# A change to a kernel

A Trainium2 kernel in raw Bass. Each change is traced through the code before it is run; then its result is given, and at the end why.

## The inputs

The reference program's inputs, by name, type and shape:

~~~text
x: float32 [16, 128, 1024]
ctx_4096: float32 [16, 128, 1024]
mask_SxS2_bk0: bool [128, 128]
L0_xattn_w_q: float32 [1024, 1024]
L0_xattn_w_k: float32 [256, 1024]
L0_xattn_w_v: float32 [256, 1024]
L0_xattn_w_out: float32 [1024, 1024]
L0_ffn_w12: float32 [2048, 1024]
L0_ffn_b12: float32 [2048]
L0_ffn_w3: float32 [1024, 1024]
L0_ffn_b3: float32 [1024]
~~~

## The kernel

This version passes the check below. Parts that the changes do not touch are left out, as marked.

~~~python
from contextlib import ExitStack
import concourse.bass as bass
from concourse import mybir
F32 = mybir.dt.float32
F16 = mybir.dt.float16
U32 = mybir.dt.uint32
U8 = mybir.dt.uint8
ALU = mybir.AluOpType
ACT = mybir.ActivationFunctionType
AX_X = mybir.AxisListType.X
RMAX = bass.bass_isa.ReduceOp.max
P = 128
D = 1024
KC = D // P
SEQ = 128
HEADS, GROUPS, DH = 32, 8, 32
HPG = HEADS // GROUPS
KV = GROUPS * DH
TOK = 16 * SEQ
U = 2
AB = U * SEQ
NB = TOK // AB
FB = 512
NF = TOK // FB
FT = FB // P
M = D
MC = M // P
HALF = 512
EPS = 1e-5
VW = DH + 2
EXPONENT = 0x7F800000
MASKED = -(2.0 ** 100)
XN_SCALE = 2.0 ** 8
W_SCALE = 2.0 ** 13
Q_FACTOR = 2.0 ** -15 * DH ** -0.5
KV_FACTOR = 2.0 ** -23
C_SCORE = 2.0 ** -9
C_OUT = 2.0 ** -16
C_HID = 2.0 ** -21
C_FFN = 2.0 ** -26
NDMA_STACK = 12
def xattn_ffn(nc, x, ctx_t, mask, wq_t, wk_t, wv_t, wo_t, w12_t, b12_t, w3_t, b3_row, out):
    x_blocks = x.rearrange("(b u p) d -> b p u d", b=NB, p=P)
    x1_dram = nc.dram_tensor("x1_scratch", (TOK, D), F32, kind="Internal").ap()
# ... lines 45 to 49 left out
    with ExitStack() as stack:
        def sb(name, shape, dt):
            return stack.enter_context(nc.sbuf_tensor(name, shape, dt))
        def sem(name):
            return stack.enter_context(nc.semaphore(name))
# ... lines 55 to 57 left out
        wstage = sb("wstage", [P, 4096], F32)
# ... lines 59 to 104 left out
        hid, o = carve(arena_work, o, 2 * MC * FB)
        hid = hid.rearrange("p (s c n) -> p s c n", s=2, c=MC)
# ... lines 107 to 111 left out
        gated = score[:, 0, :, :]
# ... lines 113 to 116 left out
        b12 = sb("b12", [P, 2 * MC], F32)
        b2_scaled = sb("b2_scaled", [P, MC], F32)
        NW = GROUPS + 2 + 4 + MC + 4
        CH_Q, CH_K, CH_V, CH_O = 0, GROUPS, GROUPS + 1, GROUPS + 2
        CH_12, CH_3 = CH_O + 4, CH_O + 4 + MC
        w_max = sb("w_max", [P, NW], F32)
        w_top = sb("w_top", [P, NW], F32)
        w_exp = sb("w_exp", [P, NW], F32)
        w_inv = sb("w_inv", [P, NW], F32)
        w_scale = sb("w_scale", [P, NW], F32)
        ctx_max = sb("ctx_max", [P, 1], F32)
        ctx_top = sb("ctx_top", [P, 1], F32)
        ctx_exp = sb("ctx_exp", [P, 1], F32)
# ... lines 130 to 132 left out
        out_base = sb("out_base", [P, 4], F32)
        c_score = sb("c_score", [P, GROUPS], F32)
        c_neg = sb("c_neg", [P, GROUPS], F32)
        c_out = sb("c_out", [P, 4], F32)
        ctx_exp_kept = sb("ctx_exp_kept", [P, 1], F32)
        c_hid = sb("c_hid", [P, MC], F32)
        c_hid_inv = sb("c_hid_inv", [P, MC], F32)
        hid_scale = sb("hid_scale", [P, MC], F32)
        c_ffn = sb("c_ffn", [P, 4], F32)
        bound = sb("bound", [P, 8], F32)
        row_max = sb("row_max", [P, 4, U * HPG], F32)
# ... lines 144 to 150 left out
        bank = [stack.enter_context(nc.psum_tensor(f"bank{i}", [P, HALF], F32)) for i in range(8)]
        B_SCORE, B_TURN, B_AV, B_ATTN_T, B_DENSE = bank[0:2], bank[2:4], bank[4], bank[5], bank[6:8]
        B_FFN = bank[4:8]
        B_XT = bank[0:4]
        s_mask, s_b12, s_b3 = sem("mask_loaded"), sem("b12_loaded"), sem("b3_loaded")
        s_wload = [sem(f"weights_loaded_{i}") for i in range(8)]
        s_wmax, s_wtop, s_wscale = sem("w_max_done"), sem("w_top_done"), sem("w_scale_done")
        s_whi, s_wready = sem("w_hi_done"), sem("w_ready")
        s_ident, s_vinit, s_maskadd = sem("ident_done"), sem("v_init_done"), sem("mask_add_done")
        s_xload, s_ctxload, s_xres = sem("x_loaded"), sem("ctx_loaded"), sem("x_res_loaded")
# ... lines 161 to 178 left out
        s_h, s_silu, s_gated, s_hhi, s_hid = sem("h_done"), sem("silu_done"), sem("gated_done"), sem("hid_hi_done"), sem("hid_ready")
        s_y, s_yread, s_out = sem("y_done"), sem("ffn_bank_read"), sem("out_stored")
        block = stack.enter_context(nc.Block())
        def dense0(t):
            return 0 if isinstance(t, int) and t == 0 else 16 * t - 4
        STEPS = GROUPS + 4
        def alone(engine):
            engine.sem_inc(s_alone, 1)
        chunks = []
# ... lines 188 to 199 left out
        last_user, w_arrival, loads = [None] * 8, [], [0] * 8
        for n, (_, _, slot, width, _, _) in enumerate(chunks):
# ... lines 202 to 206 left out
        def stage(n):
            _, _, slot, width, _, _ = chunks[n]
            if slot >= 4:
                return score[:, slot - 4, :, :].rearrange("p u n -> p (u n)")
            return wstage[:, slot * 1024:(slot + width) * 1024]
        W_OUT_AT = (CH_O, 4, {GROUPS - 1: 0, GROUPS + 1: 1, GROUPS + 3: 2}, (3, 4))
        W12_AT = (CH_12, MC, {GROUPS - 1: 0, GROUPS + 1: 1, GROUPS + 3: 2}, ())
        W12_AT_END = (CH_12, MC, {0: 3, 1: 4, 2: 5, 3: 6}, (7, 8))
        NO_SPLIT = (None, 0, {}, ())
        def rows_dst(t):
            if isinstance(t, int) and t >= NB:
                return yn[:, :, :, AB * (t - NB):AB * (t - NB) + AB]
            return xn
        @block.sync
        def _(sp):
            def load_chunk(n):
                if w_arrival[n][0]:
                    sp.wait_ge(s_wready, w_arrival[n][0])
                sp.dma_start(stage(n), chunks[n][1]).then_inc(s_wload[chunks[n][2]], 16)
# ... lines 226 to 241 left out
            def load_x(t):
                sp.wait_ge(s_xt, 4 * t)
                alone(sp)
                rows = at(x1_blocks, t - NB) if isinstance(t, int) and t >= NB else at(x_blocks, t)
                sp.dma_start(x_in, rows).then_inc(s_xload, 16)
            def store_x1(t):
                sp.wait_ge(s_dread, dense0(t + 1) if not (isinstance(t, int) and t == NB) else dense0(t) + 4)
                alone(sp)
                sp.dma_start(at(x1_blocks, t - 1), x_res).then_inc(s_x1, 16)
                if not (isinstance(t, int) and t == NB):
                    sp.wait_ge(s_x1, 16 * t)
                    alone(sp)
                    sp.dma_start(x_res, at(x_blocks, t)).then_inc(s_xres, 16)
            def iteration(t, early=(), late=(), tail=()):
                load_x(t + 1)
                for n in early:
                    load_chunk(n)
                for pair in range(GROUPS // 2):
                    sp.wait_ge(s_score, 16 * (t - 1) + 4 * pair + 4)
                    alone(sp)
                    stack_q(t, pair)
                    if pair == 2 and not (isinstance(t, int) and t == NB - 1):
                        load_ctx(t + 1)
                for n in late:
                    load_chunk(n)
                sp.wait_ge(s_score, 16 * t)
                alone(sp)
                stack_k(t)
                for n in tail:
                    load_chunk(n)
# ... lines 272 to 291 left out
            load_chunk(CH_O + 1)
            iteration(1, late=(CH_O + 2,), tail=(CH_O + 3,))
            store_x1(1)
            with sp.Fori(2, NB - 1) as t:
                iteration(t)
                store_x1(t)
            iteration(NB - 1, early=(CH_12, CH_12 + 1), late=(CH_12 + 2,), tail=(CH_12 + 3,))
            load_x(NB + 1)
            for n in range(CH_12 + 4, CH_3):
                load_chunk(n)
# ... lines 302 to 333 left out
        @block.gpsimd
        def _(pool):
            def top(n):
                pool.wait_ge(s_wmax, n + 1)
                pool.partition_all_reduce(w_top[:, chunks[n][0]:chunks[n][0] + 1],
                                          w_max[:, chunks[n][0]:chunks[n][0] + 1], P, RMAX).then_inc(s_wtop, 1)
            def root(n, r):
                pool.wait_ge(s_var, n + 1)
                pool.tensor_tensor(rstd[:, r:r + 1], var_scaled[:, r:r + 1], minus_half[:, :], ALU.pow)\
                    .then_inc(s_rstd, 1)
            def top_ctx(t):
                pool.wait_ge(s_ctxmax, t + 1)
                alone(pool)
                pool.partition_all_reduce(ctx_top[:, :], ctx_max[:, :], P, RMAX).then_inc(s_ctxtop, 1)
# ... lines 348 to 357 left out
                pool.tensor_tensor(ctx_in[:, cols], ctx_in[:, cols], spread, ALU.mult).then_inc(s_ctxhi, 1)
                pool.wait_ge(s_ctxhi, 8 * t + 2 * k + 2)
                pool.tensor_tensor(lo, ctx_in[:, cols], hi, ALU.subtract).then_inc(s_ctx, 1)
            def iteration(t, before=(), after=()):
                if not (isinstance(t, int) and t == NB):
                    top_ctx(t)
                    for k in range(4):
                        split_ctx(t, k)
                for n in before:
                    top(n)
                for u in range(U):
                    root(2 * t + 2 + u, u)
                for n in after:
                    top(n)
            pool.memset(ident[:, :], 0.0).then_inc(s_ident, 1)
            pool.wait_ge(s_ident, 1)
            pool.affine_select(out=ident[:, :], in_=ident[:, :], compare_op=ALU.not_equal, fill=1.0, base=0,
                               pattern=[[-1, P]], channel_multiplier=1).then_inc(s_ident, 1)
            pool.memset(v_aug, 0.0).then_inc(s_vinit, 1)
            pool.memset(minus_half[:, :], -0.5).then_inc(s_vinit, 1)
            pool.wait_ge(s_vinit, 2)
            pool.memset(v_aug[:, 0, :, :, DH:DH + 1], 1.0).then_inc(s_vinit, 1)
            for u in range(U):
                root(u, u)
# ... lines 382 to 387 left out
            top(CH_V)
            for u in range(U):
                root(2 + u, u)
            iteration(1, [CH_O], range(CH_O + 1, CH_12))
            with pool.Fori(2, NB - 1) as t:
                iteration(t)
            iteration(NB - 1, [CH_12], range(CH_12 + 1, CH_12 + 3))
            pool.wait_ge(s_bmax, 1)
            pool.partition_all_reduce(bound[:, 2:3], bound[:, 1:2], P, RMAX).then_inc(s_btop, 1)
            iteration(NB, range(CH_12 + 3, CH_3 - 1), [CH_3 - 1])
            pool.wait_ge(s_b3, 16)
            def ffn_block(f, prefetch):
                for u in range(FT):
                    if isinstance(f, int) and f == 0:
                        top(CH_3 + u)
                    if prefetch:
                        root(2 * NB + FT * (f + 1) + u, u % 2)
                pool.wait_ge(s_yres, 16 * f + 16)
                for u in range(FT):
                    ins = pool.tensor_tensor(y_res[:, u], y_res[:, u], b3_all, ALU.add)
                ins.then_inc(s_yresb, 1)
# ... lines 409 to 413 left out
        def _(act):
            w12_free = {CH_12: GROUPS, CH_12 + 4: GROUPS + 1, CH_12 + 5: GROUPS + 2, CH_12 + 6: GROUPS + 4}
            def high(n):
                c, _, _, _, hi, _ = chunks[n]
                act.wait_ge(s_wscale, n + 1)
                if n in w12_free:
                    act.wait_ge(s_dense, dense0(NB - 1) + w12_free[n])
                if n == CH_3:
                    act.wait_ge(s_dense, dense0(NB) + 4)
                act.activation(hi, stage(n).rearrange("p (c o) -> p c o", c=KC), ACT.Copy,
                               scale=w_scale[:, c:c + 1]).then_inc(s_whi, 1)
            def turned_hi(t):
                for q in range(4):
                    u, h = q // 2, q % 2
                    act.wait_ge(s_xt, 4 * t + q + 1)
                    if q == 0 and isinstance(t, int) and t == NB:
                        for r in range(2):
                            act.wait_ge(s_qst[r], 16 * NDMA_STACK * 2 * NB)
                        act.wait_ge(s_kst, 16 * NDMA_STACK * NB)
                    if q == 0 and not (isinstance(t, int) and t in (0, NB + 1)):
                        act.wait_ge(s_dense, dense0(t - 1) + GROUPS)
                    act.activation(rows_dst(t)[:, 0, 4 * h:4 * h + 4, P * u:P * u + P],
                                   B_XT[q][:, :].rearrange("p (c n) -> p c n", c=4), ACT.Copy).then_inc(s_xthi, 1)
            def q_hi(t, m):
                if m % 2 == 0:
                    if not (isinstance(t, int) and t == 0 and m < 4):
                        act.wait_ge(s_qst[(m // 2) % 2], 16 * NDMA_STACK * (2 * t + m // 4))
                act.wait_ge(s_dense, dense0(t) + m + 1)
                act.activation(q_part[:, (m // 2) % 2, 0, m % 2], B_DENSE[m % 2][:, 0:AB], ACT.Copy,
                               scale=Q_FACTOR).then_inc(s_dhi, 1)
            def k_hi(t, b):
                if b == 0 and not (isinstance(t, int) and t == 0):
                    act.wait_ge(s_kst, 16 * NDMA_STACK * t)
                act.wait_ge(s_dense, dense0(t) + GROUPS + b + 1)
                act.activation(k_part[:, 0, b], B_DENSE[b][:, 0:AB], ACT.Copy, scale=KV_FACTOR).then_inc(s_dhi, 1)
            def v_hi(t, u, attend):
                if u == 0 and attend:
                    act.wait_ge(s_av, 8 * t)
                act.wait_ge(s_dense, dense0(t) + GROUPS + 2 + u + 1)
                act.activation(v_aug[:, 0, u, :, 0:DH], B_DENSE[u][:, 0:KV].rearrange("p (g w) -> p g w", g=GROUPS),
                               ACT.Copy, scale=KV_FACTOR).then_inc(s_dhi, 1)
            def exps(a, m, u):
                act.wait_ge(s_neg, 8 * a + m + 1)
                for j in range(HPG):
                    s = score[:, m % 4, u, SEQ * j:SEQ * j + SEQ]
                    ins = act.activation(s, s, ACT.Exp, bias=neg_max[:, m % 4, HPG * u + j:HPG * u + j + 1],
                                         scale=c_score[:, m:m + 1])
                ins.then_inc(s_prob, 1)
            def prob_hi(a, m):
                for u in range(U):
                    if u == 0 and m >= 2:
                        act.wait_ge(s_av, 8 * a + m - 1)
                    act.wait_ge(s_pt, 16 * a + 2 * m + u + 1)
                    act.activation(prob_t[:, m % 2, 0, u], B_TURN[u][:, :], ACT.Copy).then_inc(s_pthi, 1)
            def attn_hi(t, m):
                a = t - 1
                act.wait_ge(s_ot, 8 * a + m + 1)
                if m == 0:
                    act.wait_ge(s_dense, dense0(t))
                act.activation(attn_t[:, 0, m], B_ATTN_T[:, 0:AB], ACT.Copy).then_inc(s_othi, 1)
            def iteration(t, project, attend, split=NO_SPLIT):
                a = t - 1
                first, count, at_step, at_end = split
                for s in range(STEPS):
                    if attend and 1 <= s <= GROUPS:
                        exps(a, s - 1, 0)
                    if attend and 2 <= s < GROUPS + 2:
                        prob_hi(a, s - 2)
                    if attend and 4 <= s:
                        attn_hi(t, s - 4)
                    if project and 1 <= s <= GROUPS:
                        q_hi(t, s - 1)
                    if attend and 1 <= s <= GROUPS:
                        exps(a, s - 1, 1)
                    if project and s in (GROUPS + 1, GROUPS + 2):
                        k_hi(t, s - GROUPS - 1)
                    if at_step.get(s):
                        high(first + at_step[s] - 1)
                if project:
                    v_hi(t, 0, attend)
                    v_hi(t, 1, attend)
                turned_hi(t + 1)
                for i in at_end:
                    high(first + i - 1)
            high(0)
            turned_hi(0)
            for m in range(GROUPS + 1):
                high(m + 1)
                if m:
                    q_hi(0, m - 1)
            for b in range(2):
                k_hi(0, b)
            act.wait_ge(s_vinit, 3)
            for u in range(U):
                v_hi(0, u, False)
            turned_hi(1)
            iteration(1, True, True, split=W_OUT_AT)
            with act.Fori(2, NB - 1) as t:
                iteration(t, True, True)
            iteration(NB - 1, True, True, split=W12_AT)
            iteration(NB, False, True, split=W12_AT_END)
            def y_hi(f):
                for q in range(8):
                    act.wait_ge(s_yt, 8 * (f - 1) + q + 1)
                    if q == 0:
                        act.wait_ge(s_h, 16 * f)
                    act.activation(yn[:, 0, 4 * (q % 2):4 * (q % 2) + 4, P * (q // 2):P * (q // 2) + P],
                                   B_XT[q % 4][:, :].rearrange("p (c n) -> p c n", c=4), ACT.Copy).then_inc(s_ythi, 1)
            def ffn_block(f, prefetch):
                for m in range(MC):
                    if isinstance(f, int) and f == 0 and 2 <= m < 6:
                        high(CH_3 + m - 2)
                    act.wait_ge(s_h, 16 * f + 2 * m + 1)
                    if m >= 2:
                        act.wait_ge(s_gated, 8 * f + m - 1)
                    act.activation(silu[:, m % 2], B_FFN[2 * (m % 2)][:, :], ACT.Silu, bias=b12[:, m:m + 1],
                                   scale=c_hid[:, m:m + 1]).then_inc(s_silu, 1)
                    act.wait_ge(s_gated, 8 * f + m + 1)
                    act.activation(hid[:, 0, m], gated[:, m % 2], ACT.Copy, scale=hid_scale[:, m:m + 1]).then_inc(s_hhi, 1)
                if prefetch:
                    y_hi(f + 1)
            act.wait_ge(s_const, 1)
# ... lines 536 to 637 left out
            def iteration(t, project, attend):
                a = t - 1
                for s in range(STEPS):
                    if not project and s < 4:
                        out_proj(t - 1, s, 12 + s)
                    if attend and s < GROUPS:
                        scores(t, s)
                    if attend and 2 <= s < GROUPS + 2:
                        turn_prob(a, s - 2)
                    if attend and 3 <= s < GROUPS + 3:
                        weigh(t, s - 3)
                    if attend and 4 <= s:
                        turn_attn(a, s - 4)
                    if project:
                        if s < GROUPS:
                            q_proj(t, s)
                        elif s < GROUPS + 2:
                            k_proj(t, s - GROUPS)
                        else:
                            v_proj(t, s - GROUPS - 2)
                turn_x(t + 1, attend)
                if not (isinstance(t, int) and t == NB - 1):
                    for q in range(4):
                        out_proj(t, q, 12 + q if project else q)
# ... lines 662 to 726 left out
        def _(dve):
            links = [0]
            def link(ins):
                ins.then_inc(s_chain, 1)
                links[0] += 1
                dve.wait_ge(s_chain, links[0])
            def chunk_max(n):
                c, slot = chunks[n][0], chunks[n][2]
                dve.wait_ge(s_wload[slot], w_arrival[n][1])
                dve.tensor_reduce(w_max[:, c:c + 1], stage(n), AX_X, ALU.max, apply_absolute_value=True)\
                   .then_inc(s_wmax, 1)
            def chunk_scale(n):
                c = slice(chunks[n][0], chunks[n][0] + 1)
                dve.wait_ge(s_wtop, n + 1)
                link(dve.tensor_scalar(w_top[:, c], w_top[:, c], 2.0 ** -100, None, ALU.max))
                link(dve.tensor_scalar(w_exp[:, c].bitcast(U32), w_top[:, c].bitcast(U32), EXPONENT, None,
                                       ALU.bitwise_and))
                link(dve.reciprocal(w_inv[:, c], w_exp[:, c]))
                dve.tensor_scalar(w_scale[:, c], w_inv[:, c], W_SCALE, None, ALU.mult).then_inc(s_wscale, 1)
            def chunk_lo(n):
                c, _, _, _, hi, lo = chunks[n]
                dve.wait_ge(s_whi, n + 1)
                dve.scalar_tensor_tensor(out=lo, in0=stage(n).rearrange("p (c o) -> p c o", c=KC),
                                         scalar=w_scale[:, c:c + 1], in1=hi,
                                         op0=ALU.mult, op1=ALU.subtract).then_inc(s_wready, 1)
            def row_stats(row_tile, n, r):
                for h in range(2):
                    ins = dve.bn_stats(stats[:, h, :], row_tile[:, HALF * h:HALF * h + HALF])
                ins.then_inc(s_stat, 1)
                dve.wait_ge(s_stat, 2 * n + 1)
                alone(dve)
                dve.bn_aggr(moments[:, r], stats[:, :, :].rearrange("p a b -> p (a b)")).then_inc(s_stat, 1)
                dve.wait_ge(s_stat, 2 * n + 2)
                dve.tensor_scalar(var_scaled[:, r:r + 1], moments[:, r, 1:2], EPS,
                                  XN_SCALE ** -2, ALU.add, ALU.mult).then_inc(s_var, 1)
            def normalise(row_tile, n, r):
                dve.wait_ge(s_rstd, n + 1)
                dve.tensor_scalar(row_tile, row_tile, moments[:, r, 0:1], rstd[:, r:r + 1],
                                  ALU.subtract, ALU.mult).then_inc(s_norm, 1)
            def turned_lo(t):
                for q in range(4):
                    u, h = q // 2, q % 2
                    dve.wait_ge(s_xthi, 4 * t + q + 1)
                    dst = (slice(None), slice(4 * h, 4 * h + 4), slice(P * u, P * u + P))
                    dve.tensor_tensor(rows_dst(t)[:, 1][dst], B_XT[q][:, :].rearrange("p (c n) -> p c n", c=4),
                                      rows_dst(t)[:, 0][dst], ALU.subtract).then_inc(s_xn, 1)
# ... lines 773 to 776 left out
            def q_lo(t, m):
                low(q_part[:, (m // 2) % 2, 1, m % 2], B_DENSE[m % 2][:, 0:AB], Q_FACTOR,
                    q_part[:, (m // 2) % 2, 0, m % 2], 12 * t + m + 1)
            def k_lo(t, b):
                low(k_part[:, 1, b], B_DENSE[b][:, 0:AB], KV_FACTOR, k_part[:, 0, b], 12 * t + GROUPS + b + 1)
            def v_lo(t, u):
                low(v_aug[:, 1, u, :, 0:DH], B_DENSE[u][:, 0:KV].rearrange("p (g w) -> p g w", g=GROUPS), KV_FACTOR,
                    v_aug[:, 0, u, :, 0:DH], 12 * t + GROUPS + 2 + u + 1)
# ... lines 785 to 814 left out
            def attn_lo(a, m):
                dve.wait_ge(s_othi, 8 * a + m + 1)
                dve.tensor_tensor(attn_t[:, 1, m], B_ATTN_T[:, 0:AB], attn_t[:, 0, m], ALU.subtract).then_inc(s_otread, 1)
            def ffn_factors():
                e12 = w_exp[:, CH_12:CH_12 + MC]
                link(dve.tensor_scalar(c_hid[:, :], e12, C_HID, None, ALU.mult))
                link(dve.reciprocal(c_hid_inv[:, :], c_hid[:, :]))
                link(dve.tensor_tensor(b2_scaled[:, :], b12[:, MC:2 * MC], c_hid_inv[:, :], ALU.mult))
                link(dve.tensor_reduce(bound[:, 0:1], e12, AX_X, ALU.max))
                link(dve.tensor_scalar(bound[:, 7:8], bound[:, 0:1], 2.0 ** 11, None, ALU.mult))
                dve.wait_ge(s_btop, 1)
                link(dve.tensor_tensor(bound[:, 3:4], bound[:, 7:8], bound[:, 2:3], ALU.add))
                link(dve.tensor_tensor(bound[:, 4:5], bound[:, 3:4], bound[:, 3:4], ALU.mult))
                link(dve.tensor_scalar(bound[:, 5:6].bitcast(U32), bound[:, 4:5].bitcast(U32), EXPONENT, None,
                                       ALU.bitwise_and))
                link(dve.reciprocal(bound[:, 6:7], bound[:, 5:6]))
                dve.tensor_scalar(hid_scale[:, :], c_hid[:, :], bound[:, 6:7], W_SCALE, ALU.mult, ALU.mult)\
                   .then_inc(s_const, 1)
            def output_scales(t):
                dve.tensor_scalar(c_out[:, :], out_base[:, :], ctx_exp_kept[:, 0:1], None, ALU.mult)\
                   .then_inc(s_cout, 1)
                dve.wait_ge(s_cout, t)
# ... lines 837 to 847 left out
            def block_scales(t):
                if isinstance(t, int) and t == NB:
                    dve.wait_ge(s_prob, 16 * (t - 1))
                else:
                    dve.wait_ge(s_dread, dense0(t))
                dve.tensor_scalar(c_score[:, :], score_base[:, :], ctx_exp[:, 0:1], None, ALU.mult)
                dve.tensor_scalar(c_neg[:, :], score_base[:, :], ctx_exp[:, 0:1], -1.0, ALU.mult, ALU.mult)
                dve.tensor_scalar(ctx_exp_kept[:, :], ctx_exp[:, :], 1.0, None, ALU.mult).then_inc(s_scales, 1)
                dve.wait_ge(s_scales, t)
            def ctx_max_of(t):
                dve.wait_ge(s_ctxload, 16 * t + 16)
                dve.tensor_reduce(ctx_max[:, :], ctx_in[:, :], AX_X, ALU.max, apply_absolute_value=True)\
                   .then_inc(s_ctxmax, 1)
# ... lines 861 to 867 left out
                dve.reciprocal(ctx_inv[:, :], ctx_exp[:, :]).then_inc(s_ctxstep, 1)
                dve.wait_ge(s_ctxstep, 3 * t + 3)
                dve.tensor_scalar(ctx_scale[:, :], ctx_inv[:, :], W_SCALE, None, ALU.mult).then_inc(s_ctxscale, 1)
            def position_scale(split, i):
                first, count, _, _ = split
                if i:
                    chunk_scale(first + i - 1)
            def position_split(split, i):
                first, count, _, _ = split
                if i:
                    chunk_lo(first + i - 1)
                if i is not None and i < count:
                    chunk_max(first + i)
            def iteration(t, project, attend, split=NO_SPLIT):
                a = t - 1
                at_step, at_end = split[2:]
                if not project:
                    output_scales(t - 1)
                if attend:
                    block_scales(t)
                for s in range(STEPS):
                    i = at_step.get(s)
                    if attend and s < GROUPS:
                        row_maxima(a, s)
                    if project and s == 1:
                        ctx_max_of(t)
                    if project and s == 2:
                        ctx_scale_of(t)
                    if not project and s < 4:
                        residual(t - 1, s, 12 + s)
                    if attend and 2 <= s < GROUPS + 2:
                        prob_lo(a, s - 2)
                    if attend and 3 <= s < GROUPS + 3:
                        divide(a, s - 3)
                    if attend and 4 <= s:
                        attn_lo(a, s - 4)
                    position_scale(split, i)
                    if project and 1 <= s <= GROUPS:
                        q_lo(t, s - 1)
                    if s in (GROUPS, GROUPS + 1):
                        if s == GROUPS:
                            dve.wait_ge(s_xload, 16 * t + 32)
                        row_stats(x_in[:, s - GROUPS], 2 * t + 2 + s - GROUPS, s - GROUPS)
                    if s in (GROUPS + 1, GROUPS + 2):
                        normalise(x_in[:, s - GROUPS - 1], 2 * t + 1 + s - GROUPS, s - GROUPS - 1)
                    if project and s in (GROUPS + 1, GROUPS + 2):
                        k_lo(t, s - GROUPS - 1)
                    position_split(split, i)
                if project:
                    v_lo(t, 0)
                    v_lo(t, 1)
                turned_lo(t + 1)
                for i in at_end:
                    position_scale(split, i)
                    position_split(split, i)
                if isinstance(t, int) and t == 1:
                    link(dve.tensor_scalar(out_base[:, :], w_exp[:, CH_O:CH_O + 4], w_exp[:, CH_V:CH_V + 1], C_OUT,
                                           ALU.mult, ALU.mult))
                if not project:
                    ffn_factors()
                if not (isinstance(t, int) and t == NB - 1):
                    output_scales(t)
                    for q in range(4):
                        residual(t, q, 12 + q if project else q)
            dve.wait_ge(s_xload, 16)
            for u in range(U):
                row_stats(x_in[:, u], u, u)
            for u in range(U):
                normalise(x_in[:, u], u, u)
            chunk_max(0)
            chunk_max(1)
            chunk_scale(0)
            turned_lo(0)
            for m in range(GROUPS + 2):
                if m + 2 < CH_O:
                    chunk_max(m + 2)
                if m == 2:
                    ctx_max_of(0)
                if m + 1 < CH_O:
# ... lines 947 to 963 left out
            for u in range(U):
                v_lo(0, u)
            turned_lo(1)
            iteration(1, True, True, split=W_OUT_AT)
            with dve.Fori(2, NB - 1) as t:
                iteration(t, True, True)
            iteration(NB - 1, True, True, split=W12_AT)
            dve.wait_ge(s_b12, 16)
            dve.tensor_reduce(bound[:, 1:2], b12[:, :], AX_X, ALU.max, apply_absolute_value=True).then_inc(s_bmax, 1)
            iteration(NB, False, True, split=W12_AT_END)
            def y_stats(f, u):
                if u == 0:
                    dve.wait_ge(s_yload, 16 * f)
                row_stats(y_in[:, u], 2 * NB + FT * f + u, u % 2)
# ... lines 978 to 985 left out
            def ffn_block(f, prefetch):
                start = isinstance(f, int) and f == 0
                for m in range(MC):
# ... lines 989 to 993 left out
                                             scalar=b2_scaled[:, m:m + 1], in1=silu[:, m % 2], op0=ALU.add,
                                             op1=ALU.mult).then_inc(s_gated, 1)
                    dve.wait_ge(s_hhi, 8 * f + m + 1)
                    dve.scalar_tensor_tensor(out=hid[:, 1, m], in0=gated[:, m % 2], scalar=hid_scale[:, m:m + 1],
                                             in1=hid[:, 0, m], op0=ALU.mult, op1=ALU.subtract).then_inc(s_hid, 1)
                    if start and 2 <= m < 6:
                        chunk_lo(CH_3 + m - 2)
# ... lines 1001 to 1004 left out
                    if start and 1 <= m < 5:
                        chunk_max(CH_3 + m - 1)
                if start:
                    dve.tensor_scalar(c_ffn[:, :], w_exp[:, CH_3:CH_3 + 4], bound[:, 5:6], C_FFN, ALU.mult, ALU.mult)\
                       .then_inc(s_const3, 1)
                    dve.wait_ge(s_const3, 1)
                if prefetch:
# ... lines 1012 to 1026 left out
_OUT = (16, 128, 1024)
def kernel(x, ctx_4096, mask_SxS2_bk0, L0_xattn_w_q, L0_xattn_w_k, L0_xattn_w_v, L0_xattn_w_out, L0_ffn_w12,
# ... lines 1029 to 1052 left out
    args = [nc.dram_tensor(name, a.shape, mybir.dt.from_np(a.dtype), kind="ExternalInput").ap()
            for name, a in arrays.items()]
    out = nc.dram_tensor("out", (TOK, D), F32, kind="ExternalOutput").ap()
# ... lines 1056 to 1059 left out
~~~

## The check

Each version is built for the chip and then run in the instruction-level simulator with its race detector on. The run must end, and the outputs must be finite and agree with the reference within bounds. A version can fail by a data race, a semaphore race, a deadlock, NaN or inf, wrong values, a read of memory that it has not written, or a refusal by the build. The simulator fills memory that was never written with NaN and refuses most reads of bytes that still belong to an earlier tile.

## Change 1, to the kernel above

~~~diff
--- before.py
+++ after.py
@@ -3,6 +3,7 @@
 from concourse import mybir
 F32 = mybir.dt.float32
 F16 = mybir.dt.float16
+BF16 = mybir.dt.bfloat16
 U32 = mybir.dt.uint32
 U8 = mybir.dt.uint8
 ALU = mybir.AluOpType
@@ -32,10 +33,10 @@
 MASKED = -(2.0 ** 100)
 XN_SCALE = 2.0 ** 8
 W_SCALE = 2.0 ** 13
-Q_FACTOR = 2.0 ** -15 * DH ** -0.5
-KV_FACTOR = 2.0 ** -23
-C_SCORE = 2.0 ** -9
-C_OUT = 2.0 ** -16
+Q_FACTOR = 2.0 ** -13 * DH ** -0.5
+KV_FACTOR = 2.0 ** -20
+C_SCORE = 2.0 ** -14
+C_OUT = 2.0 ** -19
 C_HID = 2.0 ** -21
 C_FFN = 2.0 ** -26
 NDMA_STACK = 12
@@ -117,13 +118,14 @@
         b12 = sb("b12", [P, 2 * MC], F32)
         b2_scaled = sb("b2_scaled", [P, MC], F32)
         NW = GROUPS + 2 + 4 + MC + 4
+        NSCALE = NW - (MC - 1)
         CH_Q, CH_K, CH_V, CH_O = 0, GROUPS, GROUPS + 1, GROUPS + 2
         CH_12, CH_3 = CH_O + 4, CH_O + 4 + MC
-        w_max = sb("w_max", [P, NW], F32)
-        w_top = sb("w_top", [P, NW], F32)
-        w_exp = sb("w_exp", [P, NW], F32)
-        w_inv = sb("w_inv", [P, NW], F32)
-        w_scale = sb("w_scale", [P, NW], F32)
+        w_max = sb("w_max", [P, NSCALE], F32)
+        w_top = sb("w_top", [P, NSCALE], F32)
+        w_exp = sb("w_exp", [P, NSCALE], F32)
+        w_inv = sb("w_inv", [P, NSCALE], F32)
+        w_scale = sb("w_scale", [P, NSCALE], F32)
         ctx_max = sb("ctx_max", [P, 1], F32)
         ctx_top = sb("ctx_top", [P, 1], F32)
         ctx_exp = sb("ctx_exp", [P, 1], F32)
@@ -135,9 +137,10 @@
         c_neg = sb("c_neg", [P, GROUPS], F32)
         c_out = sb("c_out", [P, 4], F32)
         ctx_exp_kept = sb("ctx_exp_kept", [P, 1], F32)
-        c_hid = sb("c_hid", [P, MC], F32)
-        c_hid_inv = sb("c_hid_inv", [P, MC], F32)
-        hid_scale = sb("hid_scale", [P, MC], F32)
+        w12_part = sb("w12_part", [P, 1], F32)
+        c_hid = sb("c_hid", [P, 1], F32)
+        c_hid_inv = sb("c_hid_inv", [P, 1], F32)
+        hid_scale = sb("hid_scale", [P, 1], F32)
         c_ffn = sb("c_ffn", [P, 4], F32)
         bound = sb("bound", [P, 8], F32)
         row_max = sb("row_max", [P, 4, U * HPG], F32)
@@ -154,6 +157,7 @@
         B_XT = bank[0:4]
         s_mask, s_b12, s_b3 = sem("mask_loaded"), sem("b12_loaded"), sem("b3_loaded")
         s_wload = [sem(f"weights_loaded_{i}") for i in range(8)]
+        s_wlook, s_w12max, s_w12init = sem("w12_looked_at"), sem("w12_max_step"), sem("w12_max_init")
         s_wmax, s_wtop, s_wscale = sem("w_max_done"), sem("w_top_done"), sem("w_scale_done")
         s_whi, s_wready = sem("w_hi_done"), sem("w_ready")
         s_ident, s_vinit, s_maskadd = sem("ident_done"), sem("v_init_done"), sem("mask_add_done")
@@ -209,10 +213,21 @@
             if slot >= 4:
                 return score[:, slot - 4, :, :].rearrange("p u n -> p (u n)")
             return wstage[:, slot * 1024:(slot + width) * 1024]
-        W_OUT_AT = (CH_O, 4, {GROUPS - 1: 0, GROUPS + 1: 1, GROUPS + 3: 2}, (3, 4))
-        W12_AT = (CH_12, MC, {GROUPS - 1: 0, GROUPS + 1: 1, GROUPS + 3: 2}, ())
-        W12_AT_END = (CH_12, MC, {0: 3, 1: 4, 2: 5, 3: 6}, (7, 8))
-        NO_SPLIT = (None, 0, {}, ())
+        def scale_of(n):
+            return n if n <= CH_12 else CH_12 if n < CH_3 else n - (MC - 1)
+        def col(n):
+            return slice(scale_of(n), scale_of(n) + 1)
+        W_OUT_AT = {GROUPS - 1: 0, GROUPS: 1, GROUPS + 1: 2, GROUPS + 2: 3, GROUPS + 3: 4}
+        W12_AT = {GROUPS + 1: CH_12, GROUPS + 2: CH_12 + 1, GROUPS + 3: CH_12 + 2, STEPS: CH_12 + 3}
+        W12_AT_END = {0: CH_12 + 4, 1: CH_12 + 5, 2: CH_12 + 6, 3: CH_12 + 7}
+        def split_in(t):
+            if isinstance(t, int) and t == 1:
+                return {s: CH_O + i - 1 for s, i in W_OUT_AT.items() if i}
+            if isinstance(t, int) and t == NB - 1:
+                return W12_AT
+            if isinstance(t, int) and t == NB:
+                return W12_AT_END
+            return {}
         def rows_dst(t):
             if isinstance(t, int) and t >= NB:
                 return yn[:, :, :, AB * (t - NB):AB * (t - NB) + AB]
@@ -292,9 +307,14 @@
             load_chunk(CH_O + 1)
             iteration(1, late=(CH_O + 2,), tail=(CH_O + 3,))
             store_x1(1)
+            sp.wait_ge(s_wready, CH_12)
             with sp.Fori(2, NB - 1) as t:
                 iteration(t)
+                sp.dma_start(wstage[:, :].rearrange("p (k n) -> p k n", k=2),
+                             w12_t[bass.ds((2 * t) % MC, 2)].rearrange("k p n -> p k n")).then_inc(s_wlook, 16)
                 store_x1(t)
+                sp.wait_ge(s_w12max, 2 * t - 3)
+                alone(sp)
             iteration(NB - 1, early=(CH_12, CH_12 + 1), late=(CH_12 + 2,), tail=(CH_12 + 3,))
             load_x(NB + 1)
             for n in range(CH_12 + 4, CH_3):
@@ -334,9 +354,8 @@
         @block.gpsimd
         def _(pool):
             def top(n):
-                pool.wait_ge(s_wmax, n + 1)
-                pool.partition_all_reduce(w_top[:, chunks[n][0]:chunks[n][0] + 1],
-                                          w_max[:, chunks[n][0]:chunks[n][0] + 1], P, RMAX).then_inc(s_wtop, 1)
+                pool.wait_ge(s_wmax, scale_of(n) + 1)
+                pool.partition_all_reduce(w_top[:, col(n)], w_max[:, col(n)], P, RMAX).then_inc(s_wtop, 1)
             def root(n, r):
                 pool.wait_ge(s_var, n + 1)
                 pool.tensor_tensor(rstd[:, r:r + 1], var_scaled[:, r:r + 1], minus_half[:, :], ALU.pow)\
@@ -358,16 +377,16 @@
                 pool.tensor_tensor(ctx_in[:, cols], ctx_in[:, cols], spread, ALU.mult).then_inc(s_ctxhi, 1)
                 pool.wait_ge(s_ctxhi, 8 * t + 2 * k + 2)
                 pool.tensor_tensor(lo, ctx_in[:, cols], hi, ALU.subtract).then_inc(s_ctx, 1)
-            def iteration(t, before=(), after=()):
+            def iteration(t, chunks_of=()):
                 if not (isinstance(t, int) and t == NB):
                     top_ctx(t)
                     for k in range(4):
                         split_ctx(t, k)
-                for n in before:
-                    top(n)
                 for u in range(U):
+                    if u < len(chunks_of):
+                        top(chunks_of[u])
                     root(2 * t + 2 + u, u)
-                for n in after:
+                for n in chunks_of[U:]:
                     top(n)
             pool.memset(ident[:, :], 0.0).then_inc(s_ident, 1)
             pool.wait_ge(s_ident, 1)
@@ -375,6 +394,7 @@
                                pattern=[[-1, P]], channel_multiplier=1).then_inc(s_ident, 1)
             pool.memset(v_aug, 0.0).then_inc(s_vinit, 1)
             pool.memset(minus_half[:, :], -0.5).then_inc(s_vinit, 1)
+            pool.memset(w_max[:, col(CH_12)], 0.0).then_inc(s_w12init, 1)
             pool.wait_ge(s_vinit, 2)
             pool.memset(v_aug[:, 0, :, :, DH:DH + 1], 1.0).then_inc(s_vinit, 1)
             for u in range(U):
@@ -388,13 +408,13 @@
             top(CH_V)
             for u in range(U):
                 root(2 + u, u)
-            iteration(1, [CH_O], range(CH_O + 1, CH_12))
+            iteration(1, range(CH_O, CH_12))
             with pool.Fori(2, NB - 1) as t:
                 iteration(t)
-            iteration(NB - 1, [CH_12], range(CH_12 + 1, CH_12 + 3))
+            iteration(NB - 1, [CH_12])
             pool.wait_ge(s_bmax, 1)
             pool.partition_all_reduce(bound[:, 2:3], bound[:, 1:2], P, RMAX).then_inc(s_btop, 1)
-            iteration(NB, range(CH_12 + 3, CH_3 - 1), [CH_3 - 1])
+            iteration(NB)
             pool.wait_ge(s_b3, 16)
             def ffn_block(f, prefetch):
                 for u in range(FT):
@@ -414,14 +434,20 @@
         def _(act):
             w12_free = {CH_12: GROUPS, CH_12 + 4: GROUPS + 1, CH_12 + 5: GROUPS + 2, CH_12 + 6: GROUPS + 4}
             def high(n):
-                c, _, _, _, hi, _ = chunks[n]
-                act.wait_ge(s_wscale, n + 1)
+                _, _, slot, _, hi, _ = chunks[n]
+                act.wait_ge(s_wload[slot], w_arrival[n][1])
+                act.wait_ge(s_wscale, scale_of(n) + 1)
                 if n in w12_free:
                     act.wait_ge(s_dense, dense0(NB - 1) + w12_free[n])
                 if n == CH_3:
                     act.wait_ge(s_dense, dense0(NB) + 4)
                 act.activation(hi, stage(n).rearrange("p (c o) -> p c o", c=KC), ACT.Copy,
-                               scale=w_scale[:, c:c + 1]).then_inc(s_whi, 1)
+                               scale=w_scale[:, col(n)]).then_inc(s_whi, 1)
+            def chunk_sum(n):
+                _, _, slot, _, hi, _ = chunks[n]
+                act.wait_ge(s_wload[slot], w_arrival[n][1])
+                act.activation(hi.bitcast(BF16), stage(n).rearrange("p (c o) -> p c o", c=KC), ACT.Abs,
+                               accum_out=w_max[:, col(n)]).then_inc(s_wmax, 1)
             def turned_hi(t):
                 for q in range(4):
                     u, h = q // 2, q % 2
@@ -471,14 +497,16 @@
                 if m == 0:
                     act.wait_ge(s_dense, dense0(t))
                 act.activation(attn_t[:, 0, m], B_ATTN_T[:, 0:AB], ACT.Copy).then_inc(s_othi, 1)
-            def iteration(t, project, attend, split=NO_SPLIT):
+            def iteration(t, project, attend):
                 a = t - 1
-                first, count, at_step, at_end = split
+                split = split_in(t)
                 for s in range(STEPS):
                     if attend and 1 <= s <= GROUPS:
                         exps(a, s - 1, 0)
                     if attend and 2 <= s < GROUPS + 2:
                         prob_hi(a, s - 2)
+                    if s in split:
+                        high(split[s])
                     if attend and 4 <= s:
                         attn_hi(t, s - 4)
                     if project and 1 <= s <= GROUPS:
@@ -487,19 +515,24 @@
                         exps(a, s - 1, 1)
                     if project and s in (GROUPS + 1, GROUPS + 2):
                         k_hi(t, s - GROUPS - 1)
-                    if at_step.get(s):
-                        high(first + at_step[s] - 1)
+                    if isinstance(t, int) and t == 1 and s in W_OUT_AT and W_OUT_AT[s] < 4:
+                        chunk_sum(CH_O + W_OUT_AT[s])
                 if project:
                     v_hi(t, 0, attend)
                     v_hi(t, 1, attend)
                 turned_hi(t + 1)
-                for i in at_end:
-                    high(first + i - 1)
+                if STEPS in split:
+                    high(split[STEPS])
+            chunk_sum(0)
+            chunk_sum(1)
             high(0)
             turned_hi(0)
-            for m in range(GROUPS + 1):
-                high(m + 1)
-                if m:
+            for m in range(GROUPS + 2):
+                if m + 2 < CH_O:
+                    chunk_sum(m + 2)
+                if m + 1 < CH_O:
+                    high(m + 1)
+                if 1 <= m <= GROUPS:
                     q_hi(0, m - 1)
             for b in range(2):
                 k_hi(0, b)
@@ -507,11 +540,11 @@
             for u in range(U):
                 v_hi(0, u, False)
             turned_hi(1)
-            iteration(1, True, True, split=W_OUT_AT)
+            iteration(1, True, True)
             with act.Fori(2, NB - 1) as t:
                 iteration(t, True, True)
-            iteration(NB - 1, True, True, split=W12_AT)
-            iteration(NB, False, True, split=W12_AT_END)
+            iteration(NB - 1, True, True)
+            iteration(NB, False, True)
             def y_hi(f):
                 for q in range(8):
                     act.wait_ge(s_yt, 8 * (f - 1) + q + 1)
@@ -527,9 +560,9 @@
                     if m >= 2:
                         act.wait_ge(s_gated, 8 * f + m - 1)
                     act.activation(silu[:, m % 2], B_FFN[2 * (m % 2)][:, :], ACT.Silu, bias=b12[:, m:m + 1],
-                                   scale=c_hid[:, m:m + 1]).then_inc(s_silu, 1)
+                                   scale=c_hid[:, 0:1]).then_inc(s_silu, 1)
                     act.wait_ge(s_gated, 8 * f + m + 1)
-                    act.activation(hid[:, 0, m], gated[:, m % 2], ACT.Copy, scale=hid_scale[:, m:m + 1]).then_inc(s_hhi, 1)
+                    act.activation(hid[:, 0, m], gated[:, m % 2], ACT.Copy, scale=hid_scale[:, 0:1]).then_inc(s_hhi, 1)
                 if prefetch:
                     y_hi(f + 1)
             act.wait_ge(s_const, 1)
@@ -731,23 +764,23 @@
                 links[0] += 1
                 dve.wait_ge(s_chain, links[0])
             def chunk_max(n):
-                c, slot = chunks[n][0], chunks[n][2]
+                slot = chunks[n][2]
                 dve.wait_ge(s_wload[slot], w_arrival[n][1])
-                dve.tensor_reduce(w_max[:, c:c + 1], stage(n), AX_X, ALU.max, apply_absolute_value=True)\
+                dve.tensor_reduce(w_max[:, col(n)], stage(n), AX_X, ALU.max, apply_absolute_value=True)\
                    .then_inc(s_wmax, 1)
             def chunk_scale(n):
-                c = slice(chunks[n][0], chunks[n][0] + 1)
-                dve.wait_ge(s_wtop, n + 1)
+                c = col(n)
+                dve.wait_ge(s_wtop, scale_of(n) + 1)
                 link(dve.tensor_scalar(w_top[:, c], w_top[:, c], 2.0 ** -100, None, ALU.max))
                 link(dve.tensor_scalar(w_exp[:, c].bitcast(U32), w_top[:, c].bitcast(U32), EXPONENT, None,
                                        ALU.bitwise_and))
                 link(dve.reciprocal(w_inv[:, c], w_exp[:, c]))
                 dve.tensor_scalar(w_scale[:, c], w_inv[:, c], W_SCALE, None, ALU.mult).then_inc(s_wscale, 1)
             def chunk_lo(n):
-                c, _, _, _, hi, lo = chunks[n]
+                _, _, _, _, hi, lo = chunks[n]
                 dve.wait_ge(s_whi, n + 1)
                 dve.scalar_tensor_tensor(out=lo, in0=stage(n).rearrange("p (c o) -> p c o", c=KC),
-                                         scalar=w_scale[:, c:c + 1], in1=hi,
+                                         scalar=w_scale[:, col(n)], in1=hi,
                                          op0=ALU.mult, op1=ALU.subtract).then_inc(s_wready, 1)
             def row_stats(row_tile, n, r):
                 for h in range(2):
@@ -816,12 +849,12 @@
                 dve.wait_ge(s_othi, 8 * a + m + 1)
                 dve.tensor_tensor(attn_t[:, 1, m], B_ATTN_T[:, 0:AB], attn_t[:, 0, m], ALU.subtract).then_inc(s_otread, 1)
             def ffn_factors():
-                e12 = w_exp[:, CH_12:CH_12 + MC]
+                e12 = w_exp[:, col(CH_12)]
                 link(dve.tensor_scalar(c_hid[:, :], e12, C_HID, None, ALU.mult))
                 link(dve.reciprocal(c_hid_inv[:, :], c_hid[:, :]))
-                link(dve.tensor_tensor(b2_scaled[:, :], b12[:, MC:2 * MC], c_hid_inv[:, :], ALU.mult))
-                link(dve.tensor_reduce(bound[:, 0:1], e12, AX_X, ALU.max))
-                link(dve.tensor_scalar(bound[:, 7:8], bound[:, 0:1], 2.0 ** 11, None, ALU.mult))
+                link(dve.tensor_tensor(b2_scaled[:, :], b12[:, MC:2 * MC], c_hid_inv[:, 0:1].broadcast_to([P, MC]),
+                                       ALU.mult))
+                link(dve.tensor_scalar(bound[:, 7:8], e12, 2.0 ** 11, None, ALU.mult))
                 dve.wait_ge(s_btop, 1)
                 link(dve.tensor_tensor(bound[:, 3:4], bound[:, 7:8], bound[:, 2:3], ALU.add))
                 link(dve.tensor_tensor(bound[:, 4:5], bound[:, 3:4], bound[:, 3:4], ALU.mult))
@@ -868,27 +901,28 @@
                 dve.reciprocal(ctx_inv[:, :], ctx_exp[:, :]).then_inc(s_ctxstep, 1)
                 dve.wait_ge(s_ctxstep, 3 * t + 3)
                 dve.tensor_scalar(ctx_scale[:, :], ctx_inv[:, :], W_SCALE, None, ALU.mult).then_inc(s_ctxscale, 1)
-            def position_scale(split, i):
-                first, count, _, _ = split
-                if i:
-                    chunk_scale(first + i - 1)
-            def position_split(split, i):
-                first, count, _, _ = split
-                if i:
-                    chunk_lo(first + i - 1)
-                if i is not None and i < count:
-                    chunk_max(first + i)
-            def iteration(t, project, attend, split=NO_SPLIT):
+            def look_at_w12(t):
+                dve.wait_ge(s_wlook, 16 * (t - 1))
+                dve.tensor_reduce(w12_part[:, :], wstage[:, :], AX_X, ALU.max, apply_absolute_value=True)\
+                   .then_inc(s_w12max, 1)
+                dve.wait_ge(s_w12max, 2 * t - 3)
+                top12 = w_max[:, col(CH_12)]
+                dve.tensor_tensor(top12, top12, w12_part[:, :], ALU.max).then_inc(s_w12max, 1)
+            def iteration(t, project, attend):
                 a = t - 1
-                at_step, at_end = split[2:]
+                split = split_in(t)
+                if isinstance(t, int) and t == NB - 1:
+                    dve.wait_ge(s_w12max, 2 * (NB - 3))
+                    dve.sem_inc(s_wmax, 1)
                 if not project:
                     output_scales(t - 1)
                 if attend:
                     block_scales(t)
                 for s in range(STEPS):
-                    i = at_step.get(s)
                     if attend and s < GROUPS:
                         row_maxima(a, s)
+                    if s in split and split[s] < CH_12:
+                        chunk_scale(split[s])
                     if project and s == 1:
                         ctx_max_of(t)
                     if project and s == 2:
@@ -901,7 +935,6 @@
                         divide(a, s - 3)
                     if attend and 4 <= s:
                         attn_lo(a, s - 4)
-                    position_scale(split, i)
                     if project and 1 <= s <= GROUPS:
                         q_lo(t, s - 1)
                     if s in (GROUPS, GROUPS + 1):
@@ -912,35 +945,35 @@
                         normalise(x_in[:, s - GROUPS - 1], 2 * t + 1 + s - GROUPS, s - GROUPS - 1)
                     if project and s in (GROUPS + 1, GROUPS + 2):
                         k_lo(t, s - GROUPS - 1)
-                    position_split(split, i)
+                    if s in split:
+                        chunk_lo(split[s])
+                    if s == 5 and isinstance(t, int) and t == NB - 1:
+                        chunk_scale(CH_12)
+                if isinstance(t, int) and t == 1:
+                    link(dve.tensor_scalar(out_base[:, :], w_exp[:, CH_O:CH_O + 4], w_exp[:, CH_V:CH_V + 1], C_OUT,
+                                           ALU.mult, ALU.mult))
                 if project:
                     v_lo(t, 0)
                     v_lo(t, 1)
                 turned_lo(t + 1)
-                for i in at_end:
-                    position_scale(split, i)
-                    position_split(split, i)
-                if isinstance(t, int) and t == 1:
-                    link(dve.tensor_scalar(out_base[:, :], w_exp[:, CH_O:CH_O + 4], w_exp[:, CH_V:CH_V + 1], C_OUT,
-                                           ALU.mult, ALU.mult))
+                if STEPS in split:
+                    chunk_lo(split[STEPS])
                 if not project:
                     ffn_factors()
                 if not (isinstance(t, int) and t == NB - 1):
                     output_scales(t)
                     for q in range(4):
                         residual(t, q, 12 + q if project else q)
+                        if q == 1 and not isinstance(t, int):
+                            look_at_w12(t)
             dve.wait_ge(s_xload, 16)
             for u in range(U):
                 row_stats(x_in[:, u], u, u)
             for u in range(U):
                 normalise(x_in[:, u], u, u)
-            chunk_max(0)
-            chunk_max(1)
             chunk_scale(0)
             turned_lo(0)
             for m in range(GROUPS + 2):
-                if m + 2 < CH_O:
-                    chunk_max(m + 2)
                 if m == 2:
                     ctx_max_of(0)
                 if m + 1 < CH_O:
@@ -964,13 +997,14 @@
             for u in range(U):
                 v_lo(0, u)
             turned_lo(1)
-            iteration(1, True, True, split=W_OUT_AT)
+            iteration(1, True, True)
+            dve.wait_ge(s_w12init, 1)
             with dve.Fori(2, NB - 1) as t:
                 iteration(t, True, True)
-            iteration(NB - 1, True, True, split=W12_AT)
+            iteration(NB - 1, True, True)
             dve.wait_ge(s_b12, 16)
             dve.tensor_reduce(bound[:, 1:2], b12[:, :], AX_X, ALU.max, apply_absolute_value=True).then_inc(s_bmax, 1)
-            iteration(NB, False, True, split=W12_AT_END)
+            iteration(NB, False, True)
             def y_stats(f, u):
                 if u == 0:
                     dve.wait_ge(s_yload, 16 * f)
@@ -994,7 +1028,7 @@
                                              scalar=b2_scaled[:, m:m + 1], in1=silu[:, m % 2], op0=ALU.add,
                                              op1=ALU.mult).then_inc(s_gated, 1)
                     dve.wait_ge(s_hhi, 8 * f + m + 1)
-                    dve.scalar_tensor_tensor(out=hid[:, 1, m], in0=gated[:, m % 2], scalar=hid_scale[:, m:m + 1],
+                    dve.scalar_tensor_tensor(out=hid[:, 1, m], in0=gated[:, m % 2], scalar=hid_scale[:, 0:1],
                                              in1=hid[:, 0, m], op0=ALU.mult, op1=ALU.subtract).then_inc(s_hid, 1)
                     if start and 2 <= m < 6:
                         chunk_lo(CH_3 + m - 2)
@@ -1005,7 +1039,7 @@
                     if start and 1 <= m < 5:
                         chunk_max(CH_3 + m - 1)
                 if start:
-                    dve.tensor_scalar(c_ffn[:, :], w_exp[:, CH_3:CH_3 + 4], bound[:, 5:6], C_FFN, ALU.mult, ALU.mult)\
+                    dve.tensor_scalar(c_ffn[:, :], w_exp[:, scale_of(CH_3):NSCALE], bound[:, 5:6], C_FFN, ALU.mult, ALU.mult)\
                        .then_inc(s_const3, 1)
                     dve.wait_ge(s_const3, 1)
                 if prefetch:
~~~

### Trace

1. The hunks in order.
- Constants: `BF16`; `Q_FACTOR`, `KV_FACTOR`, `C_SCORE`, `C_OUT`.
- `NSCALE = NW - (MC - 1)` = 26 - 7 = 19 columns for `w_max`, `w_top`, `w_exp`, `w_inv`, `w_scale`.
- `w12_part` new; `c_hid`, `c_hid_inv`, `hid_scale` become [P, 1].
- New semaphores `s_wlook`, `s_w12max`, `s_w12init`.
- `scale_of`, `col`, `split_in` replace the split tuples.
- SP: a wait on `s_wready`, then in the loop a load of two W12 chunks into `wstage`.
- Pool: `top` by column, new interleaving of `top` and `root`, a memset of one `w_max` column.
- ACT: `high` waits on `s_wload`; new `chunk_sum`; new positions.
- DVE: `look_at_w12`, `sem_inc` on `s_wmax`, `chunk_max` gone except for W3; `ffn_factors` with one column; `out_base` earlier.

2. Constants. `q_part` carries 2^8 · 2^13 · 2^-13 = 2^8 (2^6 before). `k_part` carries 2^26 · 2^-20 = 2^6 (2^3 before). The product is 2^14, undone by `C_SCORE = 2.0 ** -14`. V is 2^6 and Wo 2^13, so `C_OUT = 2.0 ** -19` fits. `C_HID` and `C_FFN` stay, and W12 and W3 still use a true maximum.

3. Do sums in place of maxima hurt fp16? With 1024 or 2048 values of spread σ, the sum is near 800σ to 1600σ, so its power of two is 512σ to 1024σ. Scaled weights are about 8 to 16 per σ, and lo parts are about 2^-8. K comes to about 32σ · 64 / (4 · 1024σ) = 0.5, Q to a few units. Neither overflows, and the hi/lo pair keeps about 22 bits. Closed for ordinary data.

4. `chunk_sum` operands: fp32 SBUF input, `hi.bitcast(BF16)` output of the same width, fp32 `accum_out` [P, 1]. The Trainium skill's activation-table page says the accumulator output adds the fp32 results along the free dimension, whatever output type is used, so the bf16 rounding does not enter. It lists abs in every table set.

5. Who writes `hi` when? `chunk_sum(n)` writes it as scratch and `high(n)` overwrites it. Between them: `s_wmax` to `top`, `s_wtop` to `chunk_scale`, `s_wscale` to `high`. `chunk_lo` waits `s_whi` at n + 1. `chunk_sum` covers only chunks 0 to 13, and Wo has no entry in `w12_free`, so no reuse is marked for its store.

6. Columns: `scale_of(14..21)` = 14, `scale_of(22..25)` = 15..18. `s_wmax`: 14 increments from ACT, then `dve.sem_inc(s_wmax, 1)` makes 15, then W3 makes 16 to 19. `top` waits 15 and 16..19; `s_wtop` and `s_wscale` give 15 and 16..19. `c_ffn` takes `w_exp[:, scale_of(CH_3):NSCALE]`, columns 15 to 18, four wide.

7. Can the DVE increment of `s_wmax` stand in for an ACT one? DVE passed `chunk_scale(13)` at t=1, s=11, which waits `s_wtop` 14, which follows Pool's wait for `s_wmax` 14. All ACT increments have landed by then. `chunk_max(22)` follows `chunk_scale(14)`, hence `top(14)`. Ordered.

8. The scan of W12. NB = 8, so t = 2..6. `(2 * t) % MC` gives 4, 6, 0, 2, 4: all eight chunks are seen, 4 and 5 twice. A W12 chunk is 1024 · 2048 / 8 / 128 = 2048 values per partition, so two fill `wstage`. The largest start used is 6 and 6 + 2 = 8 is inside. How the builder bounds a remainder expression is not printed.

9. Scan order. Before the loop SP waits `s_wready` 14, so every `chunk_lo` read of `wstage` is over. DVE waits `s_wlook` 16(t-1): 16 at t=2, 80 at t=6. The reduction raises `s_w12max` to 2t-3 (1, 5, 9 at t=2, 4, 6), DVE waits it before reading `w12_part`, and the max raises it to 2t-2. SP waits 2t-3 before the next load. The later reduction rewrites `w12_part` after the max has read it: many DVE instructions and a wait at `block_scales` on `s_dread`, fed by the engine's later work, lie between.

10. Does the scan deadlock? SP issues the load before `store_x1(t)`, and DVE consumes it after `q == 1`, before residuals 2 and 3 that `store_x1` awaits. SP's new wait comes after `store_x1`. No cycle. After t=6 `s_w12max` reaches 10, equal to `2 * (NB - 3)`. Early loads of chunks 14 and 15 follow SP's wait for 9, the last read of `wstage`.

11. First read of column 14: Pool's memset raises `s_w12init`, and DVE waits 1 before its loop. Pool's `top(14)` comes after DVE's wait for 10 and its `sem_inc`, so a sequencer increment does not outrun the max.

12. Start-up. ACT issues sums 0, 1, `high(0)`, then sum m+2, `high(m+1)`, `q_hi(m-1)`. `chunk_sum(8)` at m=6 needs a staging slot released by early `chunk_lo`; ACT has already issued `high(0..6)`. The middle DVE and Pool lines are left out, but the printed order has no ACT wait for later work.

13. t=1 by hand. ACT sums 10, 11, 12, 13 at the ends of s=7, 8, 9, 10, and `high` 10..13 run at s=8..11. DVE scales at the same s=8..11. Pool: `top(10)`, `root(4)`, `top(11)`, `root(5)`, `top(12)`, `top(13)`.
- DVE s=8 scales 10 before `row_stats` for `root(4)`: `top(10)` precedes `root(4)`, so it proceeds.
- DVE s=9 scales 11: `root(4)` was fed at s=8, sum 11 ended at ACT s=8.
- DVE s=10 scales 12: `root(5)` was fed at s=9. Chunk 12 loads after `chunk_lo(10)` at s=8.
- Chunk 13 loads after `stack_k(1)`, which can need `k_lo(1, 1)` at DVE s=10. ACT has already issued `k_hi(1, 1)` when it blocks on sum 13, so `k_lo` proceeds.
- DVE s=11 scales 13. No cycle.
`out_base` follows the linked `w_exp` writes.

14. t=7. DVE scales 14 at s=5; `top(14)` follows `split_ctx(7)`, which needs the context scale of s=2. `high(14)` at s=9 waits `s_dense` for eight Q projections. Loads 16 and 17 need `chunk_lo` 14 and 15, at s=9 and 10. Chunk 17 is split after `turned_hi(8)`, whose stack waits precede SP's tail load. No cycle.

15. t=8. Chunks 18..21 run at s=0..3, where 20 and 21 formerly ran at the end. Could chunk 21's store still be in use? `w12_free` makes 20 wait for the last V projection of t=7, and 21 follows it on ACT. The store's address is left out, so this stays open only if it shares bytes with iteration 8's buffers.

16. W12 loads in `high`: `act.wait_ge(s_wload[slot], w_arrival[n][1])` replaces the wait that went with `chunk_max`. DVE's `chunk_lo` inherits it through `s_whi`.

17. `ffn_factors`: `bound[:, 0:1]` is no longer written and no printed line reads it; `bound[:, 7:8]` now comes from `e12`. The one-column scalars match `c_hid[:, 0:1]` and `hid_scale[:, 0:1]`. `b2_scaled` multiplies by a broadcast column.

18. Weighing. No fault is certain. The riskiest new access is the loop's load into `wstage`, closed by `sp.wait_ge(s_w12max, 2 * t - 3)` and `sp.wait_ge(s_wready, CH_12)`. The left-out address of chunk 21's store and the dynamic remainder index leave residual risk, the former as a data race. The forecast is a pass.

Verdict before the run: it passes the check (chance of passing: 70 in 100).

### Result

The version passed the check.

## Why change 1 passed

A near version deadlocked:

~~~text
DeadlockException: Deadlock detected!
simulate(): machine quiescent with 20 timeline(s) still parked — deadlock:
  core 0 I-1115: parked on SemWait { wait: SyncWait { sync_type: semaphore, id: 116, ant_name: Some("w_scale_done"), wait_mode: sem_ge_imm, wait_value: Some(12), wait_reg: None }, receive_overhead_ns: 8 }
  core 0 I-215: parked on SemWait { wait: SyncWait { sync_type: semaphore, id: 139, ant_name: Some("dense_read"), wait_mode: sem_ge_imm, wait_value: Some(22), wait_reg: None }, receive_overhead_ns: 0 }
[cut]
~~~

From that version to this one:

~~~diff
--- before.py
+++ after.py
@@ -378,14 +378,14 @@
                 pool.wait_ge(s_ctxhi, 8 * t + 2 * k + 2)
                 pool.tensor_tensor(lo, ctx_in[:, cols], hi, ALU.subtract).then_inc(s_ctx, 1)
-            def iteration(t, before=(), after=()):
+            def iteration(t, chunks_of=()):
                 if not (isinstance(t, int) and t == NB):
                     top_ctx(t)
                     for k in range(4):
                         split_ctx(t, k)
-                for n in before:
-                    top(n)
                 for u in range(U):
+                    if u < len(chunks_of):
+                        top(chunks_of[u])
                     root(2 * t + 2 + u, u)
-                for n in after:
+                for n in chunks_of[U:]:
                     top(n)
             pool.memset(ident[:, :], 0.0).then_inc(s_ident, 1)
@@ -409,5 +409,5 @@
             for u in range(U):
                 root(2 + u, u)
-            iteration(1, [CH_O], range(CH_O + 1, CH_12))
+            iteration(1, range(CH_O, CH_12))
             with pool.Fori(2, NB - 1) as t:
                 iteration(t)
@@ -912,4 +912,7 @@
                 a = t - 1
                 split = split_in(t)
+                if isinstance(t, int) and t == NB - 1:
+                    dve.wait_ge(s_w12max, 2 * (NB - 3))
+                    dve.sem_inc(s_wmax, 1)
                 if not project:
                     output_scales(t - 1)
@@ -945,6 +948,5 @@
                     if s in split:
                         chunk_lo(split[s])
-                    if s == 0 and isinstance(t, int) and t == NB - 1:
-                        dve.sem_inc(s_wmax, 1)
+                    if s == 5 and isinstance(t, int) and t == NB - 1:
                         chunk_scale(CH_12)
                 if isinstance(t, int) and t == 1:
@@ -997,4 +999,5 @@
             turned_lo(1)
             iteration(1, True, True)
+            dve.wait_ge(s_w12init, 1)
             with dve.Fori(2, NB - 1) as t:
                 iteration(t, True, True)
~~~

The change was most likely to break in the pass t = 1, where the Wo scales moved to s = 8..11 and meet the row statistics in Pool's in-order stream.

In the near version Pool issued `top(10)`, `root(4)`, `root(5)`, and only then `top(11)`. `root(5)` waits for `s_var` 6, which `row_stats` feeds at DVE's s = 9. In that same step `chunk_scale(11)` comes first and waits for `s_wtop` 12, so DVE and Pool wait on each other. ACT's `high(11)` waits for `s_wscale` at 12, the value parked on `w_scale_done` in the message. The message does not name the DVE and Pool pair; that part is read from the code.

The passing version calls `top(chunks_of[u])` before each `root`, so of the two roots only `root(4)`, fed at s = 8, stands ahead of `top(11)`.

The near version held a second cycle, not run: `chunk_scale(CH_12)` at s = 0 of t = 7 needs a `top` that follows `top_ctx(7)`, fed by `ctx_max_of(7)` at s = 1. It now runs at s = 5.

The cycle is read from the code, with each engine meeting its waits in program order.

On a chip. No chip run of this version is shown, and a pass in the simulator leaves that open.

The trace in hindsight. The forecast was right. Step 13 decided it: it interleaved Pool's `top` and `root` with DVE's s = 8..11 and checked `top(11)` against `root(4)` and `top(12)` against `root(5)`. Step 14 did the same for `chunk_scale(CH_12)` at s = 5. Step 4 credits its page with more than it says: the activation-table page does not speak of the output type beside the accumulator, and abs in every table set is stated on the ScalarE page.

Step 3 rests on ordinary data, step 9 on unprinted feeders of `s_dread` for the rewrite of `w12_part`, step 12 on left-out start-up lines, and step 15 on an unprinted address. The pass settles, for the simulator only, the remainder index of step 8 and the store of chunk 21 that step 15 left open.

To carry over. When work on one engine moves to an earlier step and waits on a second engine, list the second engine's instructions in program order ahead of the awaited one, and check that none waits for something the first engine issues later.
